# A change to a kernel

A Trainium2 kernel in Tile for eight cores. Each change is traced through the code before it is run; then its result is given, and at the end why.

## The inputs

From the reference program:

~~~python
kernel_name = 'mk_prb_d1_jaxref_r8_0222c1'
~~~

The reference program's inputs, by name, type and shape, before any split over the cores:

~~~text
L0_attn_q_input: bfloat16 [4, 512, 256]
L0_attn_Wq: bfloat16 [256, 256]
L0_attn_bq: bfloat16 [256]
L0_attn_Wk: bfloat16 [16, 256]
L0_attn_bk: bfloat16 [16]
L0_attn_Wv: bfloat16 [16, 256]
L0_attn_bv: bfloat16 [16]
L0_attn_Wo: bfloat16 [256, 256]
L0_attn_bo: bfloat16 [256]
L0_ffn_w_router: bfloat16 [256, 32]
L0_ffn_corr_bias: bfloat16 [32]
L0_ffn_gate_w: bfloat16 [32, 256, 176]
L0_ffn_up_w: bfloat16 [32, 256, 176]
L0_ffn_down_w: bfloat16 [32, 176, 256]
L0_ffn_sh_gate_w: bfloat16 [256, 352]
L0_ffn_sh_up_w: bfloat16 [256, 352]
L0_ffn_sh_down_w: bfloat16 [352, 256]
~~~

## The kernel

This version passes the check below.

~~~python
import concourse.bass as bass
import concourse.tile as tile
from concourse import mybir
from concourse.masks import make_identity
BF = mybir.dt.bfloat16
F32 = mybir.dt.float32
ALU = mybir.AluOpType
ACT = mybir.ActivationFunctionType
AX = mybir.AxisListType
T = 512
NT = 4
D = 256
E = 32
EL = 16
M = 176
NH = 8
JG = 11
JR = 2 * JG
JT = JR + 2
SAFE2 = 4900.0
ALL8 = [list(range(8))]
PE, DVE, ACTE, POOL, SP = (mybir.EngineType.PE, mybir.EngineType.DVE, mybir.EngineType.Activation, mybir.EngineType.Pool, mybir.EngineType.SP)
def input_shard_spec():
    b = ("core_a", "core_b")
    return {
        "L0_attn_q_input": (b, None, None),
        "L0_attn_Wq": ("hbm", None),
        "L0_attn_bq": ("hbm",),
        "L0_attn_Wo": (None, "hbm"),
        "L0_ffn_gate_w": ("hbm", None, None),
        "L0_ffn_up_w": ("hbm", None, None),
        "L0_ffn_down_w": ("hbm", None, None),
        "L0_ffn_sh_gate_w": (None, "hbm"),
        "L0_ffn_sh_up_w": (None, "hbm"),
        "L0_ffn_sh_down_w": ("hbm", None),
    }
def kernel(tc, ins, outs):
    nc = tc.nc
    out = outs[0]
    x_d = ins["L0_attn_q_input"]
    with (
        tc.sbuf_pool(name="const", bufs=1) as cp,
        tc.sbuf_pool(name="wts", bufs=1) as wp,
        tc.sbuf_pool(name="act", bufs=1) as ap,
        tc.sbuf_pool(name="small", bufs=1) as sp,
        tc.sbuf_pool(name="work", bufs=4) as kp,
        tc.manual_schedule(),
    ):
        x_sb = ap.tile([128, NT, D], BF, name="x_sb")
        xr = x_d[0, :, :].rearrange("(n p) d -> p n d", p=128)
        wq_sb = wp.tile([128, D], BF, name="wq_sb")
        wkv_sb = wp.tile([32, D], BF, name="wkv_sb")
        wr = wp.tile([128, 2, E], BF, name="wr")
        gw = wp.tile([128, 2, EL + 1, M], BF, name="gw")
        uw = wp.tile([128, 2, EL + 1, M], BF, name="uw")
        dw = wp.tile([128, JT, D], BF, name="dw")
        cbias = wp.tile([128, E], BF, name="cbias")
        wo_sb = wp.tile([128, 2, 128], BF, name="wo_sb")
        bo_b = wp.tile([128, D], BF, name="bo_b")
        nc.sync.dma_start(out=x_sb[:, 0:2, :], in_=xr[:, 0:2, :])
        nc.scalar.dma_start(out=x_sb[:, 2:4, :], in_=xr[:, 2:4, :])
        nc.sync.dma_start(out=wq_sb[:], in_=ins["L0_attn_Wq"][:, :])
        nc.scalar.dma_start(out=wkv_sb[0:16, :], in_=ins["L0_attn_Wk"][:, :])
        nc.gpsimd.dma_start(out=wkv_sb[16:32, :], in_=ins["L0_attn_Wv"][:, :])
        nc.scalar.preload_act_table_set("natural_log_exp_and_others")
        nc.sync.dma_start(out=gw[:, :, EL, :], in_=ins["L0_ffn_sh_gate_w"][:, :].rearrange("(p k) m -> p k m", k=2))
        nc.sync.dma_start(out=uw[:, :, EL, :], in_=ins["L0_ffn_sh_up_w"][:, :].rearrange("(p k) m -> p k m", k=2))
        for g in range(2):
            for w, nm in ((gw, "L0_ffn_gate_w"), (uw, "L0_ffn_up_w")):
                for k in range(2):
                    nc.sync.dma_start(out=w[:, k, g * 8 : (g + 1) * 8, :],
                                      in_=ins[nm][g * 8 : (g + 1) * 8, :, :].rearrange("e (p k) m -> k p e m", k=2)[k])
        for g in range(2):
            nc.sync.dma_start(out=dw[:, g * JG : (g + 1) * JG, :],
                              in_=ins["L0_ffn_down_w"][g * 8 : (g + 1) * 8, :, :].rearrange("e m h -> (e m) h").rearrange("(p j) h -> p j h", j=JG))
        nc.sync.dma_start(out=dw[:, JR, :], in_=ins["L0_ffn_sh_down_w"][0:128, :])
        nc.sync.dma_start(out=dw[0:48, JR + 1, :], in_=ins["L0_ffn_sh_down_w"][128:176, :])
        wqT = wp.tile([128, 2, 2, 4, 32], BF, name="wqT")
        wkT = wp.tile([128, 2, 4, 32], BF, name="wkT")
        wvT = wp.tile([128, 2, 17], BF, name="wvT")
        bq_r = wp.tile([1, 2, 4, 32], BF, name="bq_r")
        bk_r = wp.tile([1, 4, 32], BF, name="bk_r")
        bv_r = wp.tile([1, 17], BF, name="bv_r")
        ones = cp.tile([128, 128], BF, name="ones")
        eps = sp.tile([128, 1], F32, name="eps")
        nc.vector.memset(ones[:], 1.0)
        nc.vector.memset(wqT[:], 0.0)
        nc.vector.memset(bq_r[:], 0.0)
        nc.vector.memset(bk_r[:], 0.0)
        nc.vector.memset(bv_r[:], 1.0)
        nc.vector.memset(bk_r[:, :, 16:17], 1.0)
        nc.vector.memset(eps[:], 1e-5)
        nc.vector.memset(wkT[:], 0.0)
        nc.vector.memset(wvT[:], 0.0)
        kz = ap.tile([128, 4, T], BF, name="kz")
        nc.vector.memset(kz[:], 0.0)
        ident = cp.tile([128, 128], BF, name="ident")
        make_identity(nc, ident[:])
        nc.gpsimd.dma_start(out=bq_r[:, :, :, 0:16], in_=ins["L0_attn_bq"][:].rearrange("(o s j d) -> o (s j) d", o=1, s=2, j=4))
        nc.gpsimd.dma_start(out=bk_r[:, :, 0:16], in_=ins["L0_attn_bk"][:].unsqueeze(0).unsqueeze(0).broadcast_to([1, 4, 16]))
        nc.gpsimd.dma_start(out=bv_r[:, 0:16], in_=ins["L0_attn_bv"][:].unsqueeze(0))
        nc.gpsimd.dma_start(out=wr[:], in_=ins["L0_ffn_w_router"][:, :].rearrange("(p k) e -> p k e", k=2))
        nc.gpsimd.dma_start(out=cbias[:], in_=ins["L0_ffn_corr_bias"][:].partition_broadcast(128))
        hsel = sp.tile([128, 4], BF, name="hsel")
        with nc.allow_low_precision("0 / 1 sums"):
            nc.vector.tensor_reduce(out=hsel[:], in_=ident[:].rearrange("p (j d) -> p j d", d=32), axis=AX.X, op=ALU.add)
        nmask = cp.tile([128, 128], F32, name="nmask")
        nc.gpsimd.memset(nmask[:], 0.0)
        nc.gpsimd.affine_select(out=nmask[:], in_=nmask[:], pattern=[[-1, 128]], base=0, channel_multiplier=1,
                                compare_op=ALU.is_gt, fill=-1e30)
        mpad = ap.tile([128, NT, 4, 32], BF, name="mpad")
        nc.gpsimd.memset(mpad[:], 0.0)
        nc.gpsimd.dma_start(out=wo_sb[:], in_=ins["L0_attn_Wo"][:, :].rearrange("(n p) h -> p n h", p=128))
        nc.gpsimd.dma_start(out=bo_b[:], in_=ins["L0_attn_bo"][:].partition_broadcast(128))
        shw = wp.tile([128, 2, 112], BF, name="shw")
        nc.gpsimd.memset(shw[:, :, 48:64], 0.0)
        nc.gpsimd.tensor_copy(out=shw[:, :, 0:48], in_=gw[:, :, EL, 128:176])
        nc.gpsimd.tensor_copy(out=shw[:, :, 64:112], in_=uw[:, :, EL, 128:176])
        pid = nc.gpsimd.partition_id()
        e_lo = (pid % 2) * EL
        stats = sp.tile([128, NT, 6], F32, name="stats")
        mv = sp.tile([128, NT, 2], F32, name="mv")
        rstd = sp.tile([128, NT], F32, name="rstd")
        xn = ap.tile([128, NT, D], BF, name="xn")
        xnT = ap.tile([128, 2, T], BF, name="xnT")
        xT = ap.tile([128, 2, T], BF, name="xT")
        qT = ap.tile([128, 2, T], BF, name="qT")
        sq = ap.tile([128, 3, T], BF, name="sq")
        v1 = ap.tile([128, NT, 17], BF, name="v1")
        woT = wp.tile([128, D], BF, name="woT")
        bcol = sp.tile([128, 3], F32, name="bcol")
        lgs = sp.tile([128, NT + 1, E], F32, name="lgs")
        flag = sp.tile([128, 1], mybir.dt.int32, name="flag")
        at = ap.tile([128, NT, 128], BF, name="at")
        hT = ap.tile([128, JT, T], BF, name="hT")
        cB = ap.tile([128, 2, T], BF, name="cB")
        mrow = sp.tile([128, NT, 4], F32, name="mrow")
        with tc.psum_pool(name="ps_p", bufs=1) as pp:
            xn_ps = [pp.tile([128, 2, 2, 128], BF, name=f"xn_ps{m}") for m in range(2)]
            w_ps = pp.tile([128, 2, 256], BF, name="w_ps")
            xt_ps = [pp.tile([128, 2, 2, 128], BF, name="xt_ps0", tag="w0")]
            warm = pp.tile([128, T], F32, name="warm")
            xt_ps.append(pp.tile([128, 2, 2, 128], BF, name="xt_ps1", tag="w1"))
            m_ps = pp.tile([128, T], F32, name="m_ps")
            k_ps = pp.tile([128, T], F32, name="k_ps")
            lg = m_ps[:, 0 : (NT + 1) * E].rearrange("p (n e) -> p n e", e=E)
            v_ps = m_ps[:, 192 : 192 + NT * 17].rearrange("p (n d) -> p n d", d=17)
            b_ps = m_ps[:, 300:303]
            wz = wqT[:, 0:2].rearrange("p k s j d -> p (k s j d)")
            def warmup(n):
                for i in range(n):
                    nc.tensor.matmul(warm[:], lhsT=ones[:], rhs=ones[:].unsqueeze(1).broadcast_to([128, 4, 128]), start=True, stop=True)
            def xt(m):
                for n in (2 * m, 2 * m + 1):
                    for k in range(2):
                        nc.tensor.transpose(xt_ps[m][:, n % 2, k, :], x_sb[:, n, k::2], ident[:])
            def xtcopy(m):
                nc.scalar.copy(out=xT[:, :, m * 256 : (m + 1) * 256].rearrange("p k (n t) -> p n k t", n=2), in_=xt_ps[m][:])
            def rs(m):
                r2 = rstd[:, 2 * m : 2 * m + 2]
                nc.scalar.activation(out=r2, in_=mv[:, 2 * m : 2 * m + 2, 1], func=ACT.Ln, bias=eps[:])
                nc.scalar.activation(out=r2, in_=r2, func=ACT.Exp, scale=-0.5)
            def xnorm(m):
                for n in (2 * m, 2 * m + 1):
                    nc.vector.tensor_scalar(out=xn[:, n, :], in0=x_sb[:, n, :], scalar1=mv[:, n, 0:1], scalar2=rstd[:, n : n + 1],
                                            op0=ALU.subtract, op1=ALU.mult)
            def xnt(m):
                for n in (2 * m, 2 * m + 1):
                    for k in range(2):
                        nc.tensor.transpose(xn_ps[m][:, n % 2, k, :], xn[:, n, k::2], ident[:])
                (nc.vector.tensor_copy if m else nc.scalar.copy)(
                    out=xnT[:, :, m * 256 : (m + 1) * 256].rearrange("p k (n t) -> p n k t", n=2), in_=xn_ps[m][:])
            warmup(5)
            for m in range(2):
                for n in (2 * m, 2 * m + 1):
                    nc.vector.bn_stats(out=stats[:, n, :], in_=x_sb[:, n, :])
                for n in (2 * m, 2 * m + 1):
                    nc.vector.bn_aggr(out=mv[:, n, :], in_=stats[:, n, :])
            xt(0)
            rs(0)
            xtcopy(0)
            warmup(1)
            for k in range(2):
                nc.tensor.transpose(w_ps[:, k, 0:128], wq_sb[:, k::2], ident[:])
                nc.tensor.transpose(w_ps[:, k, 128:160], wkv_sb[:, k::2], ident[0:32, 0:32])
            xt(1)
            rs(1)
            xtcopy(1)
            xnorm(0)
            xnorm(1)
            nc.vector.tensor_copy(out=wkT[:, :, :, 0:16], in_=w_ps[:, :, 128:144].unsqueeze(2).broadcast_to([128, 2, 4, 16]))
            nc.vector.tensor_copy(out=wqT[:, :, :, :, 0:16].rearrange("p k s j d -> p k (s j) d"),
                                  in_=w_ps[:, :, 0:128].rearrange("p k (a d) -> p k a d", d=16))
            warmup(1)
            xnt(0)
            nc.scalar.preload_act_table_set("exp_and_others")
            for s in range(2):
                nc.tensor.matmul(b_ps[:, s : s + 1], lhsT=bq_r[:, s, :, :].rearrange("o j d -> o (j d)"), rhs=ones[0:1, 0:1], start=True, stop=True)
            nc.tensor.matmul(b_ps[:, 2:3], lhsT=bk_r[:].rearrange("o j d -> o (j d)"), rhs=ones[0:1, 0:1], start=True, stop=True)
            xnt(1)
            nc.vector.tensor_copy(out=bcol[:], in_=b_ps)
            nc.vector.tensor_copy(out=wvT[:, :, 0:16], in_=w_ps[:, :, 144:160])
            q_ps = [pp.tile([128, T], F32, name=f"q_ps{s}", tag=f"w{s}") for s in range(2)]
            for k in range(2):
                nc.tensor.matmul(k_ps[:], lhsT=wkT[:, k, :, :].rearrange("p j d -> p (j d)"), rhs=xnT[:, k, :], start=(k == 0), stop=(k == 1))
            for s in range(2):
                for k in range(2):
                    nc.tensor.matmul(q_ps[s][:], lhsT=wqT[:, k, s, :, :].rearrange("p j d -> p (j d)"), rhs=xnT[:, k, :], start=(k == 0), stop=(k == 1))
            def kcopy(j, lo, hi):
                p = slice(32 * j, 32 * j + 32)
                if j < 2:
                    nc.scalar.activation(out=kz[p, j, lo:hi], in_=k_ps[p, lo:hi], func=ACT.Identity, bias=bcol[p, 2:3])
                else:
                    nc.vector.tensor_scalar(out=kz[p, j, lo:hi], in0=k_ps[p, lo:hi], scalar1=bcol[p, 2:3], scalar2=None, op0=ALU.add)
            def qcopy(s):
                nc.vector.tensor_scalar(out=qT[:, s, :], in0=q_ps[s][:], scalar1=bcol[:, s : s + 1], scalar2=0.25, op0=ALU.add, op1=ALU.mult)
            def square(i, t):
                nc.vector.tensor_tensor(out=sq[:, i, :], in0=t, in1=t, op=ALU.mult)
            kcopy(0, 0, 128)
            kcopy(1, 0, 128)
            qcopy(0)
            kcopy(0, 128, T)
            kcopy(1, 128, T)
            qcopy(1)
            for n in range(NT):
                for k in range(2):
                    nc.tensor.matmul(v_ps[:, n, :], lhsT=xnT[:, k, n * 128 : (n + 1) * 128], rhs=wvT[:, k, :], start=(k == 0), stop=False)
                nc.tensor.matmul(v_ps[:, n, :], lhsT=ones[0:1, :], rhs=bv_r[:], start=False, stop=True)
            for k in range(2):
                nc.tensor.matmul(lg[:, NT, :], lhsT=ones[:], rhs=wr[:, k, :], start=(k == 0), stop=(k == 1))
            for n in range(NT):
                for k in range(2):
                    nc.tensor.matmul(lg[:, n, :], lhsT=xT[:, k, n * 128 : (n + 1) * 128], rhs=wr[:, k, :], start=(k == 0), stop=(k == 1))
            nc.vector.tensor_copy(out=v1[:], in_=v_ps)
            nc.vector.tensor_copy(out=lgs[:], in_=lg)
            square(0, qT[:, 0, :])
            square(1, qT[:, 1, :])
            square(2, kz[:, 0, :])
            kcopy(2, 0, T)
            kcopy(3, 0, T)
        with (
            tc.psum_pool(name="ps_st", bufs=2, reuse_waits="tile") as pst,
            tc.psum_pool(name="ps_f", bufs=3, reuse_waits="tile") as pf,
            tc.psum_pool(name="ps_o", bufs=1, reuse_waits="tile") as po,
        ):
            KB = ((0,), (1, 3), (2,))
            UW = (512, 512, 256)
            qTf = qT[:].rearrange("p s t -> p (s t)")
            def scores(u, s):
                pair, i = divmod(u, 3)
                st = pst.tile([128, 2, T], F32, name="st", tag="st")
                for hh in range(2):
                    j = (2 * pair + hh) % 4
                    c = 0
                    for sb in KB[i]:
                        w = T - 128 * sb
                        nc.tensor.matmul(st[:, hh, c : c + w], lhsT=kz[:, j, sb * 128 : (sb + 1) * 128], rhs=qTf[:, bass.ds(s * T + sb * 128, w)],
                                         start=True, stop=True, skip_group_check=True)
                        c += w
                return st
            pu = {}
            def newp(u):
                i = u % 3
                pu[u] = kp.tile([128, 2, UW[i]], BF, name=f"p{i}", tag=f"p{i}", bufs=3)
            def expo(u, st):
                nc.scalar.activation(out=pu[u][:], in_=st[:, :, 0 : UW[u % 3]], func=ACT.Exp)
            def mask(u):
                c = 0
                for sb in KB[u % 3]:
                    d = pu[u][:, :, c : c + 128]
                    nc.gpsimd.affine_select(out=d, in_=d, pattern=[[0, 2], [1, 128]], base=0, channel_multiplier=-1,
                                            compare_op=ALU.is_gt, fill=0.0)
                    c += T - 128 * sb
            def pv(h, o):
                pair, hh = divmod(h, 2)
                for n in range(NT):
                    for sb in range(n + 1):
                        p = pu[3 * pair + (0, 1, 2, 1)[sb]]
                        c = (384 if sb == 3 else 0) + (n - sb) * 128
                        nc.tensor.matmul(o[:, h % 4, n, :], lhsT=p[:, hh, c : c + 128], rhs=v1[:, sb, :], start=(sb == 0), stop=(sb == n))
            def norm(s, o):
                den = kp.tile([128, 4, NT, 1], F32, name="den")
                nc.vector.tensor_scalar(out=den[:], in0=o[:, :, :, 16:17], scalar1=1e-37, scalar2=None, op0=ALU.max)
                nc.vector.reciprocal(out=den[:], in_=den[:])
                nc.vector.tensor_tensor(out=at[:, :, bass.ds(s * 64, 64)].rearrange("p n (h d) -> p h n d", d=16), in0=o[:, :, :, 0:16],
                                        in1=den[:].broadcast_to([128, 4, NT, 16]), op=ALU.mult)
            def row_max(s):
                for n in range(NT):
                    w = (n + 1) * 128
                    nh = min(4, T // w)
                    for j in range(0, 4, nh):
                        t = pf.tile([128, T], F32, name="s_ps", tag="f")
                        tv = t[:, 0 : nh * w].rearrange("p (j s) -> p j s", j=nh)
                        nc.tensor.matmul(tv, lhsT=qTf[:, bass.ds(s * T + n * 128, 128)], rhs=kz[:, j : j + nh, 0:w], start=True, stop=True)
                        nc.vector.tensor_tensor(out=tv[:, :, w - 128 : w], in0=tv[:, :, w - 128 : w],
                                                in1=nmask[:].unsqueeze(1).broadcast_to([128, nh, 128]), op=ALU.add)
                        nc.vector.tensor_reduce(out=mrow[:, n, j : j + nh], in_=tv, axis=AX.X, op=ALU.max, negate=True)
                    if n == 0:
                        nc.vector.memset(mrow[0:1, 0, :], 0.0)
                    nc.vector.tensor_copy(out=mpad[:, n, :, 16:17], in_=mrow[:, n, :].unsqueeze(2))
                t = pf.tile([128, T], BF, name="m_ps", tag="f")
                for n in range(NT):
                    nc.tensor.transpose(t[:, n * 128 : (n + 1) * 128], mpad[:, n, :, :].rearrange("p j d -> p (j d)"), ident[:])
                qs = qTf[:, bass.ds(s * T, T)]
                nc.vector.tensor_tensor(out=qs, in0=qs, in1=t[:], op=ALU.add)
            def bound():
                qn = po.tile([128, NT, 3, 4], F32, name="qn_ps", tag="o")
                for n in range(NT):
                    for s in (0, 1):
                        nc.tensor.matmul(qn[:, n, s, :], lhsT=sq[:, s, n * 128 : (n + 1) * 128], rhs=hsel[:], start=True, stop=True)
                    nc.tensor.matmul(qn[:, n, 2, 0:1], lhsT=sq[:, 2, n * 128 : (n + 1) * 128], rhs=ones[:, 0:1], start=True, stop=True)
                b2 = sp.tile([128, 2], BF, name="b2")
                nc.vector.tensor_reduce(out=b2[:, 0:1], in_=qn[:, :, 0:2, :], axis=AX.XYZ, op=ALU.max)
                nc.vector.tensor_reduce(out=b2[:, 1:2], in_=qn[:, :, 2, 0:1], axis=AX.XY, op=ALU.max)
                yield
                br = po.tile([128, 2, 128], F32, name="br_ps", tag="o")
                for a in range(2):
                    nc.tensor.matmul(br[0:1, a, :], lhsT=b2[:, a : a + 1], rhs=ident[:], start=True, stop=True)
                b1 = sp.tile([128, 3], F32, name="b1")
                nc.vector.tensor_reduce(out=b1[0:1, 0:2], in_=br[0:1, :, :], axis=AX.X, op=ALU.max)
                nc.vector.tensor_tensor(out=b1[0:1, 2:3], in0=b1[0:1, 0:1], in1=b1[0:1, 1:2], op=ALU.mult)
                nc.vector.tensor_scalar(out=flag[0:1, :], in0=b1[0:1, 2:3], scalar1=SAFE2, scalar2=None, op0=ALU.is_le)
                yield
            r1 = sp.tile([128, NT, E], F32, name="r1")
            msk = sp.tile([128, NT, E], F32, name="msk")
            sc = sp.tile([128, NT, E], F32, name="sc")
            sfc = sp.tile([128, NT, E], F32, name="sfc")
            cmb = sp.tile([128, NT, EL], BF, name="cmb")
            def router():
                nc.gpsimd.tensor_tensor(out=r1[:], in0=lgs[:, NT, :].unsqueeze(1).broadcast_to([128, NT, E]),
                                                in1=mv[:, :, 0:1].broadcast_to([128, NT, E]), op=ALU.mult)
                nc.gpsimd.tensor_tensor(out=r1[:], in0=lgs[:, 0:NT, :], in1=r1[:], op=ALU.subtract)
                nc.gpsimd.tensor_tensor(out=r1[:], in0=r1[:], in1=rstd[:].unsqueeze(2).broadcast_to([128, NT, E]), op=ALU.mult)
                yield
                nc.scalar.activation(out=sc[:], in_=r1[:], func=ACT.Exp, scale=-1.0)
                yield
                nc.gpsimd.tensor_scalar(out=sc[:], in0=sc[:], scalar1=1.0, scalar2=None, op0=ALU.add)
                nc.vector.reciprocal(out=sc[:], in_=sc[:])
                nc.gpsimd.tensor_tensor(out=sfc[:], in0=sc[:], in1=cbias[:].unsqueeze(1).broadcast_to([128, NT, E]), op=ALU.add)
                yield
                v4 = sfc[:].rearrange("p n (g a b) -> p (n g) a b", a=2, b=2)
                mx = sp.tile([128, NT * 8, 2], F32, name="mx")
                mn = sp.tile([128, NT * 8, 2], F32, name="mn")
                gs = sp.tile([128, NT * 8], F32, name="gs")
                nc.vector.tensor_tensor(out=mx[:], in0=v4[:, :, :, 0], in1=v4[:, :, :, 1], op=ALU.max)
                nc.vector.tensor_tensor(out=mn[:], in0=v4[:, :, :, 0], in1=v4[:, :, :, 1], op=ALU.min)
                nc.vector.tensor_tensor(out=mn[:], in0=mx[:], in1=mn[:], op=ALU.add)
                nc.vector.tensor_tensor(out=gs[:], in0=mx[:, :, 0], in1=mx[:, :, 1], op=ALU.add)
                nc.vector.tensor_tensor(out=mn[:, :, 0], in0=mn[:, :, 0], in1=mn[:, :, 1], op=ALU.max)
                nc.vector.tensor_tensor(out=gs[:], in0=gs[:], in1=mn[:, :, 0], op=ALU.max)
                yield
                t8 = sp.tile([128, NT, 8], F32, name="t8")
                for n in range(NT):
                    nc.vector.max(out=t8[:, n, :], in_=gs[:, n * 8 : (n + 1) * 8])
                pen = sp.tile([128, NT, 8], F32, name="pen")
                gs3 = gs[:].rearrange("p (n g) -> p n g", g=8)
                nc.vector.tensor_tensor(out=pen[:], in0=gs3, in1=t8[:, :, 3:4].broadcast_to([128, NT, 8]), op=ALU.is_lt)
                yield
                nc.vector.scalar_tensor_tensor(
                    out=msk[:].rearrange("p n (g a) -> p (n g) a", a=4),
                    in0=pen[:].rearrange("p n g -> p (n g)").unsqueeze(2).broadcast_to([128, NT * 8, 4]), scalar=-1e30,
                    in1=sfc[:].rearrange("p n (g a) -> p (n g) a", a=4), op0=ALU.mult, op1=ALU.add)
                t8b = sp.tile([128, NT, 8], F32, name="t8b")
                for n in range(NT):
                    nc.vector.max(out=t8b[:, n, :], in_=msk[:, n, :])
                nc.vector.tensor_tensor(out=msk[:], in0=msk[:], in1=t8b[:, :, 5:6].broadcast_to([128, NT, E]), op=ALU.is_ge)
                yield
            def cols(w, jt, k):
                if jt < JR:
                    g, j = divmod(jt, JG)
                    return w[:, k, g * 8 : (g + 1) * 8, :].rearrange("p e m -> p (e m)")[:, j::JG]
                return w[:, k, EL, 0:128]
            def gate_up(jt, pool, tag):
                g = pool.tile([128, T], F32, name="g_ps", tag=tag)
                if jt == JT - 1:
                    for k in range(2):
                        nc.tensor.matmul(g[0:112, :], lhsT=shw[:, k, :], rhs=xnT[:, k, :], start=(k == 0), stop=(k == 1))
                    yield g, None
                    yield g[0:48, :], g[64:112, :]
                    return
                for k in range(2):
                    nc.tensor.matmul(g[:], lhsT=cols(gw, jt, k), rhs=xnT[:, k, :], start=(k == 0), stop=(k == 1))
                yield g, None
                u = pool.tile([128, T], F32, name="u_ps", tag=tag)
                for k in range(2):
                    nc.tensor.matmul(u[:], lhsT=cols(uw, jt, k), rhs=xnT[:, k, :], start=(k == 0), stop=(k == 1))
                yield g[:], u[:]
            def early_tanh(jt, g):
                r = 128 if jt < JT - 1 else 48
                e = kp.tile([128, T], F32, name="eg", tag="eg", bufs=2)
                nc.scalar.activation(out=e[0:r, :], in_=g, func=ACT.Tanh, scale=0.5)
                return e[0:r, :]
            def early_mul(jt, e, g, u):
                r = 128 if jt < JT - 1 else 48
                nc.vector.scalar_tensor_tensor(out=e, in0=e, scalar=1.0, in1=g, op0=ALU.add, op1=ALU.mult)
                nc.vector.scalar_tensor_tensor(out=hT[0:r, jt, :], in0=e, scalar=0.5, in1=u, op0=ALU.mult, op1=ALU.mult)
            def attend(units, set_of, fill=None):
                o = None
                for u in range(units + 3):
                    if u < units:
                        st = scores(u, set_of(u))
                        newp(u)
                        expo(u, st)
                        mask(u)
                    if fill:
                        fill(u)
                    if u >= 5 and (u - 5) % 3 == 0:
                        pair = (u - 5) // 3
                        if pair % 2 == 0:
                            o = po.tile([128, 4, NT, 17], F32, name="o_ps", tag="o")
                        for h in (2 * pair, 2 * pair + 1):
                            pv(h, o)
                        if pair % 2:
                            norm(set_of(3 * pair), o)
            gens, rt, bd = {}, router(), bound()
            def gate(jt):
                gens[jt] = gate_up(jt, pf, "f")
                next(gens[jt])
            def up(jt):
                g, u = next(gens[jt])
                early_mul(jt, early_tanh(jt, g), g, u)
            STEPS = {
                0: (lambda: next(rt),),
                1: (lambda: gate(JR),),
                2: (lambda: up(JR), lambda: next(rt)),
                3: (lambda: next(bd), lambda: gate(JR + 1), lambda: up(JR + 1), lambda: next(rt)),
                4: (lambda: next(bd), lambda: gate(0), lambda: next(rt)),
                5: (lambda: up(0),),
                6: (lambda: gate(1), lambda: next(rt)),
                7: (lambda: up(1), lambda: next(rt)),
                9: (lambda: gate(2),),
                10: (lambda: up(2),),
                11: (lambda: gate(3), lambda: up(3)),
                12: (lambda: gate(4), lambda: up(4)),
            }
            def fill(u):
                for step in STEPS.get(u, ()):
                    step()
            attend(12, lambda u: u // 6, fill)
            safe = nc.values_load(flag[0:1, 0:1], engines=(PE, DVE, ACTE, POOL, SP), min_val=0, max_val=1)
            with tc.If(safe < 1, preferred_fallthrough_block=False):
                with tc.For_i(0, 2) as s:
                    row_max(s)
                    attend(6, lambda u: s)
        xb = ap.tile([128, NT, D], F32, name="xb")
        cx = sp.tile([128, NT, EL, 16], BF, name="cx")
        nc.gpsimd.tensor_tensor(out=cmb[:], in0=msk[:, :, bass.ds(e_lo, EL)], in1=sc[:, :, bass.ds(e_lo, EL)], op=ALU.mult)
        nc.gpsimd.tensor_copy(out=cx[:], in_=cmb[:].unsqueeze(3).broadcast_to([128, NT, EL, 16]))
        for n in range(NT):
            nc.gpsimd.tensor_tensor(out=xb[:, n, :], in0=x_sb[:, n, :], in1=bo_b[:], op=ALU.add)
        atT = ap.tile([128, NT, 128], BF, name="atT")
        po_sb = ap.tile([128, NT, D], BF, name="po_sb")
        every = ap.tile([128, NT, 8, D], BF, name="every")
        fin = ap.tile([128, NT, 4, D], BF, name="fin")
        out_r = out[:, :, :].rearrange("b (n p) d -> n p b d", p=128)
        with tc.psum_pool(name="ps_gu", bufs=7, reuse_waits="tile") as pg, tc.psum_pool(name="ps_x", bufs=1, reuse_waits="tile") as px:
            def rows(jt):
                gen = gate_up(jt, pg, "gu")
                next(gen)
                g, u = next(gen)
                sg = kp.tile([128, T], BF, name="sg")
                nc.scalar.activation(out=sg[:], in_=g, func=ACT.Silu)
                nc.vector.tensor_tensor(out=hT[:, jt, :], in0=u, in1=sg[:], op=ALU.mult)
            def weigh(j0, j1):
                n = j1 - j0
                nc.vector.tensor_tensor(out=hT[:, j0:j1, :], in0=hT[:, j0:j1, :],
                                        in1=cB[:, j0 // JG, :].unsqueeze(1).broadcast_to([128, n, T]), op=ALU.mult)
            WEIGH = {8: (0, 2), 9: (2, 4), 10: (4, 6), 11: (6, 8), 12: (8, 10), 13: (10, 11), 15: (11, 13), 16: (13, 15),
                     18: (15, 17), 20: (17, 19), 21: (19, 22)}
            for jt in range(5, JR):
                rows(jt)
                if jt == 5:
                    t = px.tile([128, D], BF, name="tpo", tag="x")
                    for k in range(2):
                        nc.tensor.transpose(t[:, k * 128 : (k + 1) * 128], wo_sb[:, k, :], ident[:])
                    nc.scalar.copy(out=woT[:], in_=t[:])
                if jt in (6, 7):
                    t = px.tile([128, T], BF, name="cb_ps", tag="x")
                    for n in range(NT):
                        nc.tensor.transpose(t[:, n * 128 : (n + 1) * 128],
                                            cx[:, n, (jt - 6) * 8 : (jt - 5) * 8, :].rearrange("p e r -> p (e r)"), ident[:])
                    nc.scalar.copy(out=cB[:, jt - 6, :], in_=t[:])
                if jt == 8:
                    t = px.tile([128, T], BF, name="at_ps", tag="x")
                    for n in range(NT):
                        nc.tensor.transpose(t[:, n * 128 : (n + 1) * 128], at[:, n, :], ident[:])
                    nc.scalar.copy(out=atT[:].rearrange("p n t -> p (n t)"), in_=t[:])
                if jt in WEIGH:
                    weigh(*WEIGH[jt])
            with tc.collective(replica_groups=ALL8, shared_outs=[every[:]], sems=4) as cc:
                def finish(n):
                    cc.wait_inc(cc.sems[n], 16, acquire=[every[:, n, :, :]])
                    ev = every[:, n, :, :].rearrange("p (b two) d -> p b two d", two=2)
                    for i, q in enumerate((nc.sync, nc.scalar)):
                        b = slice(2 * i, 2 * i + 2)
                        nc.vector.tensor_tensor(out=fin[:, n, b, :], in0=ev[:, b, 0, :], in1=ev[:, b, 1, :], op=ALU.add)
                        q.dma_start(out=out_r[n][:, b, :], in_=fin[:, n, b, :])
                for n in range(NT):
                    ts = slice(n * 128, (n + 1) * 128)
                    y = pg.tile([128, D], F32, name="y_ps", tag="gu")
                    nc.tensor.matmul(y[:], lhsT=atT[:, n, :], rhs=woT[:], start=True, stop=False)
                    for i, jt in enumerate((JR, JR + 1, *range(JR))):
                        r = 128 if jt < JT - 1 else 48
                        nc.tensor.matmul(y[:], lhsT=hT[0:r, jt, ts], rhs=dw[0:r, jt, :], start=False, stop=(i == JT - 1))
                    nc.vector.scalar_tensor_tensor(out=po_sb[:, n, :], in0=xb[:, n, :], scalar=0.5, in1=y[:], op0=ALU.mult, op1=ALU.add)
                    cc.remote_dma_broadcast_einops(every[:, n, :, :], po_sb[:, n, :], remote_sem=cc.sems[n], repeat="R p f -> S p R f")
                    if n:
                        finish(n - 1)
                finish(NT - 1)
~~~

## The check

Each version is built for the chip and then run in the instruction-level simulator with its race detector on. The run must end, and the outputs must be finite and agree with the reference within bounds. A version can fail by a data race, a semaphore race, a deadlock, NaN or inf, wrong values, a read of memory that it has not written, or a refusal by the build. The simulator fills memory that was never written with NaN and refuses most reads of bytes that still belong to an earlier tile. Tile gives a tile its slot at its first write; tiles of one tag take their slots in the order in which the code first writes them, while other ready work may be reordered; a deadlock over slots is found when the kernel is built.

## Change 1, to the kernel above

~~~diff
--- before.py
+++ after.py
@@ -332,10 +332,9 @@
                 nc.gpsimd.tensor_tensor(out=r1[:], in0=lgs[:, 0:NT, :], in1=r1[:], op=ALU.subtract)
                 nc.gpsimd.tensor_tensor(out=r1[:], in0=r1[:], in1=rstd[:].unsqueeze(2).broadcast_to([128, NT, E]), op=ALU.mult)
                 yield
-                nc.scalar.activation(out=sc[:], in_=r1[:], func=ACT.Exp, scale=-1.0)
-                yield
-                nc.gpsimd.tensor_scalar(out=sc[:], in0=sc[:], scalar1=1.0, scalar2=None, op0=ALU.add)
-                nc.vector.reciprocal(out=sc[:], in_=sc[:])
+                nc.scalar.activation(out=sc[:], in_=r1[:], func=ACT.Tanh, scale=0.5)
+                yield
+                nc.gpsimd.tensor_scalar(out=sc[:], in0=sc[:], scalar1=0.5, scalar2=0.5, op0=ALU.mult, op1=ALU.add)
                 nc.gpsimd.tensor_tensor(out=sfc[:], in0=sc[:], in1=cbias[:].unsqueeze(1).broadcast_to([128, NT, E]), op=ALU.add)
                 yield
                 v4 = sfc[:].rearrange("p n (g a b) -> p (n g) a b", a=2, b=2)
@@ -424,14 +423,12 @@
                 1: (lambda: gate(JR),),
                 2: (lambda: up(JR), lambda: next(rt)),
                 3: (lambda: next(bd), lambda: gate(JR + 1), lambda: up(JR + 1), lambda: next(rt)),
-                4: (lambda: next(bd), lambda: gate(0), lambda: next(rt)),
+                4: (lambda: gate(0), lambda: next(bd)),
                 5: (lambda: up(0),),
-                6: (lambda: gate(1), lambda: next(rt)),
-                7: (lambda: up(1), lambda: next(rt)),
-                9: (lambda: gate(2),),
-                10: (lambda: up(2),),
-                11: (lambda: gate(3), lambda: up(3)),
-                12: (lambda: gate(4), lambda: up(4)),
+                8: (lambda: gate(1),),
+                9: (lambda: up(1),),
+                11: (lambda: gate(2), lambda: up(2)),
+                12: (lambda: gate(3), lambda: up(3)),
             }
             def fill(u):
                 for step in STEPS.get(u, ()):
@@ -444,8 +441,6 @@
                     attend(6, lambda u: s)
         xb = ap.tile([128, NT, D], F32, name="xb")
         cx = sp.tile([128, NT, EL, 16], BF, name="cx")
-        nc.gpsimd.tensor_tensor(out=cmb[:], in0=msk[:, :, bass.ds(e_lo, EL)], in1=sc[:, :, bass.ds(e_lo, EL)], op=ALU.mult)
-        nc.gpsimd.tensor_copy(out=cx[:], in_=cmb[:].unsqueeze(3).broadcast_to([128, NT, EL, 16]))
         for n in range(NT):
             nc.gpsimd.tensor_tensor(out=xb[:, n, :], in0=x_sb[:, n, :], in1=bo_b[:], op=ALU.add)
         atT = ap.tile([128, NT, 128], BF, name="atT")
@@ -461,32 +456,36 @@
                 sg = kp.tile([128, T], BF, name="sg")
                 nc.scalar.activation(out=sg[:], in_=g, func=ACT.Silu)
                 nc.vector.tensor_tensor(out=hT[:, jt, :], in0=u, in1=sg[:], op=ALU.mult)
-            def weigh(j0, j1):
-                n = j1 - j0
-                nc.vector.tensor_tensor(out=hT[:, j0:j1, :], in0=hT[:, j0:j1, :],
-                                        in1=cB[:, j0 // JG, :].unsqueeze(1).broadcast_to([128, n, T]), op=ALU.mult)
-            WEIGH = {8: (0, 2), 9: (2, 4), 10: (4, 6), 11: (6, 8), 12: (8, 10), 13: (10, 11), 15: (11, 13), 16: (13, 15),
-                     18: (15, 17), 20: (17, 19), 21: (19, 22)}
-            for jt in range(5, JR):
+            def weigh(j0, j1, n):
+                ts = slice(n * 128, (n + 1) * 128)
+                nc.vector.tensor_tensor(out=hT[:, j0:j1, ts], in0=hT[:, j0:j1, ts],
+                                        in1=cB[:, j0 // JG, ts].unsqueeze(1).broadcast_to([128, j1 - j0, 128]), op=ALU.mult)
+            WEIGH = {15: (0, 6), 16: (6, JG), 18: (JG, 17), 20: (17, 19), 21: (19, 22)}
+            for jt in range(4, JR):
                 rows(jt)
-                if jt == 5:
+                if jt == 4:
                     t = px.tile([128, D], BF, name="tpo", tag="x")
                     for k in range(2):
                         nc.tensor.transpose(t[:, k * 128 : (k + 1) * 128], wo_sb[:, k, :], ident[:])
                     nc.scalar.copy(out=woT[:], in_=t[:])
-                if jt in (6, 7):
+                if jt in (6, 7, 8):
+                    next(rt)
+                if jt == 8:
+                    nc.gpsimd.tensor_tensor(out=cmb[:], in0=msk[:, :, bass.ds(e_lo, EL)], in1=sc[:, :, bass.ds(e_lo, EL)], op=ALU.mult)
+                    nc.gpsimd.tensor_copy(out=cx[:], in_=cmb[:].unsqueeze(3).broadcast_to([128, NT, EL, 16]))
+                if jt in (12, 13):
                     t = px.tile([128, T], BF, name="cb_ps", tag="x")
                     for n in range(NT):
                         nc.tensor.transpose(t[:, n * 128 : (n + 1) * 128],
-                                            cx[:, n, (jt - 6) * 8 : (jt - 5) * 8, :].rearrange("p e r -> p (e r)"), ident[:])
-                    nc.scalar.copy(out=cB[:, jt - 6, :], in_=t[:])
-                if jt == 8:
+                                            cx[:, n, (jt - 12) * 8 : (jt - 11) * 8, :].rearrange("p e r -> p (e r)"), ident[:])
+                    nc.scalar.copy(out=cB[:, jt - 12, :], in_=t[:])
+                if jt == 6:
                     t = px.tile([128, T], BF, name="at_ps", tag="x")
                     for n in range(NT):
                         nc.tensor.transpose(t[:, n * 128 : (n + 1) * 128], at[:, n, :], ident[:])
                     nc.scalar.copy(out=atT[:].rearrange("p n t -> p (n t)"), in_=t[:])
                 if jt in WEIGH:
-                    weigh(*WEIGH[jt])
+                    weigh(*WEIGH[jt], 0)
             with tc.collective(replica_groups=ALL8, shared_outs=[every[:]], sems=4) as cc:
                 def finish(n):
                     cc.wait_inc(cc.sems[n], 16, acquire=[every[:, n, :, :]])
@@ -502,6 +501,10 @@
                     for i, jt in enumerate((JR, JR + 1, *range(JR))):
                         r = 128 if jt < JT - 1 else 48
                         nc.tensor.matmul(y[:], lhsT=hT[0:r, jt, ts], rhs=dw[0:r, jt, :], start=False, stop=(i == JT - 1))
+                    if n < 2:
+                        for m in ((1,), (2, 3))[n]:
+                            weigh(0, JG, m)
+                            weigh(JG, JR, m)
                     nc.vector.scalar_tensor_tensor(out=po_sb[:, n, :], in0=xb[:, n, :], scalar=0.5, in1=y[:], op0=ALU.mult, op1=ALU.add)
                     cc.remote_dma_broadcast_einops(every[:, n, :, :], po_sb[:, n, :], remote_sem=cc.sems[n], repeat="R p f -> S p R f")
                     if n:
~~~

### Trace

1. The diff by hunk, in order.
   - Router: `ACT.Exp` with scale -1, add 1 and reciprocal become `ACT.Tanh` with scale 0.5, then `scalar1=0.5, scalar2=0.5` mult/add on GpSimd. Buffers are `r1`, `sc`, `sfc`.
   - `STEPS`: fewer `next(rt)` calls; at u=4 `gate(0)` precedes `next(bd)`; gates 1, 2, 3 move; gate 4 goes. Tags are `f`, `o`, `eg`.
   - The `cmb` and `cx` writes leave their place before `xb`.
   - `weigh` gains a token block `n`; `WEIGH` shrinks; rows run from 4; `next(rt)` runs at jt 6, 7, 8; `cmb`/`cx` at 8; `cB` at 12, 13; `atT` at 6. The PSUM tag is `x`.
   - Output loop: `weigh` for blocks 1, 2, 3 after the matmuls of n=0 and n=1.

2. Router arithmetic. The old value is 1/(1+exp(-r)), and the new one is 0.5*tanh(r/2)+0.5, the same function. Does it lose too much? Absolute rounding is near 1e-7; a very negative logit loses relative precision, but its weight is then tiny. Selection can change for scores closer than that. GpSimd reads and writes `sc` in SBUF with two immediates, which touches no PSUM. `sc` is written by ScalarE before GpSimd reads it, and Tile tracks that pair. The Trainium skill lists tanh in the exp table set, and the same segment already uses `ACT.Tanh` in `early_tanh`. Removing the reciprocal also removes a DVE write of `sc`; the next reader, `sfc`, now follows the GpSimd write directly.

3. Are the generator steps still complete? The router yields after `r1`, after the tanh, after `sfc`, after `gs`, after `pen`, and after the last `msk`: six. Calls are u=0, 2, 3 and jt=6, 7, 8: six. At u=3 the third call writes `sfc`; jt=6 makes `mx`, `mn`, `gs`; jt=7 makes `t8`, `pen`; jt=8 makes `msk`. No call passes the last yield, so no StopIteration, and `msk` is finished before `cmb` reads it.

4. Can the generator resume after the PSUM pools of attention have closed? It allocates only from `sp`, opened in the outer `with`. Names are distinct with bufs=1, and the sizes are unchanged, so the SBUF sum does not grow. None of its tiles is in PSUM. `rt` is a function-level name and stays reachable. `lgs`, `mv` and `rstd` are consumed by the first step at u=0, before anything else could replace them.

5. Bound and flag. `next(bd)` at u=3 writes `qn` in tag `o` (one slot) and `b2`; at u=4 it writes `br` and then `flag`. The first `o_ps` is made at u=5, since `(u - 5) % 3 == 0` holds there and fill precedes it. So the slot order is qn, br, o_ps, each read by DVE before the next write. Swapping `gate(0)` ahead of `br` puts two PE matmuls in front; they need `gw`, `xnT` and an `f` slot. Could the three `f` slots block? JR took a g and a u, JR+1 took a g only (its u lies in the same tile), then jt 0 takes g. Earlier tiles are freed by `early_mul`, issued before. No cycle forms. `flag` is written before `values_load`.

6. Gates. gate/up pairs are 0 at 4/5, 1 at 8/9, 2 at 11, 3 at 12. `attend(12)` runs u to 14 and calls `fill` for each, so all fire. Each pair takes two `f` tiles of three, consumed by its own `up`. Hence `hT` columns 0 to 3 come from here, and `range(4, JR)` writes 4 to 21; JR and JR+1 come from u=2 and 3. All 24 are written, once each.

7. The `x` tag has one slot. New order: `tpo` at jt 4, `at_ps` at 6, `cb_ps` at 12 and 13. Each is written by PE transposes and drained by one ScalarE copy before the next first write. `at` was completed by `norm` in the attention phase, or by the loop under the `If`, both earlier in program order. At 1 KiB per partition each fits a bank.

8. `cmb` and `cx`. At jt=8 GpSimd reads `msk`, `sc` and `e_lo`, a Pool value used on Pool as before. `cx` is first read at jt=12, so its writer precedes. Slices: jt=12 reads experts 0:8 into `cB[:, 0]`, jt=13 reads 8:16 into `cB[:, 1]`. The old offset was 6; the new `jt - 12` and `jt - 11` agree with it. Does any consumer of `cB` come earlier? The first is `weigh` at jt=15.

9. Weighing block 0. jt=15: 0 to 5; 16: 6 to 10; 18: 11 to 16; 20: 17, 18; 21: 19 to 21. These cover 0 to 21 once. Each row is written before: at 18 rows up to 18 exist; at 21 `rows(21)` comes first in the body. `j0 // JG` gives 0, 0, 1, 1, 1, and no range crosses row 11. Shapes are [128, j1-j0, 128] on both sides, all bf16, at partition 0, so both SBUF inputs start in one quadrant.

10. Blocks 1 to 3. In iteration n=0, `((1,), (2, 3))[0]` weighs block 1 with (0, 11) and (11, 22); in n=1 it weighs 2 and 3. The matmuls of n=1 follow the block 1 weighing, n=2 and n=3 follow 2 and 3. Is any block weighed twice or missed? 0 by `WEIGH`, then 1, 2, 3 once each. Rows JR and JR+1 stay unweighted, as for the shared expert before.

11. Is in-place `hT` safe against PE? The n=0 matmuls read columns 0:128 while DVE writes 128:256, so bytes are disjoint; the n=1 matmuls read what DVE wrote, a true dependency on one tile that Tile guards with a semaphore. Does a wait loop arise? DVE does the weighing before the `po_sb` add for n=0; the weighing needs only `cB` and `hT`, both done, and `y` needs only block 0. At n=1, `finish(0)` waits on remote arrivals, which every core sends after its own n=0 add, issued before. Nothing there waits on later work.

12. Weight of findings: none of the steps left a fault. The riskiest new access is the matmul of n=1 reading `hT` weighed inside the collective section; `weigh(0, JG, m)` and `weigh(JG, JR, m)` with m=1 in iteration 0 close it. A remaining small risk is the tanh form of the routing score near a tie. The forecast is that the version passes.

Verdict before the run: it passes the check (chance of passing: 89 in 100).

### Result

The version passed the check.

## Why change 1 passed

A near version deadlocked:

~~~text
concourse.bass_interp.DeadlockException: Deadlock detected!
Tile br_ps_455 (needed by I-456, InstMatmult from kernel.py::318) is waiting for a slot of tag 'o' of pool 'ps_o' (bufs=1); all of that tag's slots are held by o_ps_412.
If the tiles on a line above must be live at the same time, raise bufs= for their tag or give some of them another tag.
Core 0, ins I-457, InstMatmult from kernel.py::318 deadlocked waiting for instruction I-456, InstMatmult from kernel.py::318 to start in instruction I-457
Core 0, ins I-459, InstTensorReduce from kernel.py::320 deadlocked waiting for instruction I-457, InstMatmult from kernel.py::318 to complete in instruction I-459
[cut]
~~~

From that version to this one:

~~~diff
--- before.py
+++ after.py
@@ -423,9 +423,7 @@
                 1: (lambda: gate(JR),),
                 2: (lambda: up(JR), lambda: next(rt)),
-                3: (lambda: gate(JR + 1), lambda: up(JR + 1), lambda: next(rt)),
-                4: (lambda: next(bd),),
-                5: (lambda: gate(0),),
-                6: (lambda: up(0),),
-                7: (lambda: next(bd),),
+                3: (lambda: next(bd), lambda: gate(JR + 1), lambda: up(JR + 1), lambda: next(rt)),
+                4: (lambda: gate(0), lambda: next(bd)),
+                5: (lambda: up(0),),
                 8: (lambda: gate(1),),
                 9: (lambda: up(1),),
~~~

The near version broke at tag `o` of pool `ps_o`, opened with `bufs=1`. Three kinds of tile share that slot: `qn_ps` and `br_ps` from `bound()`, and `o_ps` from `attend`. `o_ps` is created when `u >= 5 and (u - 5) % 3 == 0` and `pair % 2 == 0`, so first at u=5. It stays live until `norm`, which runs for odd pairs, first at u=8.

In this version both `next(bd)` calls fall at u=3 and u=4. `qn_ps` is reduced into `b2`, and `br_ps` into `b1`, by VectorE before u=5. Each tile's readers are issued before the next tile's first write, so `o_ps` finds the slot free.

The near version had its `next(bd)` calls at u=4 and u=7. The second fell after the `pv` writes of u=5 and before the `norm` of u=8. `br_ps` then needed the slot that `o_ps` held, and the matmuls and `norm` that would free it stood later. The message says exactly this: `br_ps_455` waits for tag 'o', "all of that tag's slots are held by o_ps_412". That tiles of one tag take its slots in code order comes from the check's text; the single slot comes from `bufs=1` and the message. By the check's text such a deadlock is found at build, before the kernel runs.

On a chip. No chip run of this version is shown, and a pass in the simulator leaves that open.

The trace in hindsight. Step 5 decided it: it put `qn`, `br` and `o_ps` in order on the single slot and took u=5 as the first `o_ps`.

Its count of `f` tiles holds too: JR takes two, JR+1 one, jt 0 two, each drained by its `up`. Step 11's "finish(0) waits on remote arrivals" is loose: `cc.wait_inc` holds no engine by default; the reads of `every` wait. Step 7 is false in "At 1 KiB per partition each": `tpo` is `[128, D]` in BF, which is 512 bytes per partition, and only `at_ps` and `cb_ps` take 1 KiB. All of them still fit a bank, so its conclusion stands.

The pass shows that, for the check's inputs, the tanh form doubted in steps 2 and 12 keeps the outputs within the bounds.

To carry over. When a change moves steps of a generator among the iterations of a loop under `tc.manual_schedule()`, list each allocation on a one-slot tag in code order, and check that no tile asks for the slot between another tile's first write and its last read.
